# A change to a kernel

A Trainium2 kernel in raw Bass. Each change is traced through the code before it is run; then its result is given, and at the end why.

## The inputs

From the reference program:

~~~python
kernel_name = 'mk_conv_attn_hybrid_d2_conv_nhwc256_r4_748602'
~~~

The reference program's inputs, by name, type and shape:

~~~text
x: float32 [8, 16, 16, 64]
L0_conv_om_kernel: float32 [3, 3, 64, 27]
L0_conv_om_bias: float32 [27]
L0_conv_kernel: float32 [576, 64]
L0_conv_bias: float32 [1, 1, 1, 64]
L1_attn_ln_gamma: float32 [64]
L1_attn_ln_beta: float32 [64]
L1_attn_f_in_proj_w: float32 [256, 64]
L1_attn_f_conv_w: float32 [128, 1, 4]
L1_attn_f_conv_b: float32 [128]
L1_attn_f_x_proj_w: float32 [48, 128]
L1_attn_f_dt_proj_w: float32 [128, 16]
L1_attn_f_dt_proj_b: float32 [128]
L1_attn_f_A_log: float32 [128, 16]
L1_attn_f_D: float32 [128]
L1_attn_f_out_proj_w: float32 [64, 128]
L1_attn_b_in_proj_w: float32 [256, 64]
L1_attn_b_conv_w: float32 [128, 1, 4]
L1_attn_b_conv_b: float32 [128]
L1_attn_b_x_proj_w: float32 [48, 128]
L1_attn_b_dt_proj_w: float32 [128, 16]
L1_attn_b_dt_proj_b: float32 [128]
L1_attn_b_A_log: float32 [128, 16]
L1_attn_b_D: float32 [128]
L1_attn_b_out_proj_w: float32 [64, 128]
L1_ffn_W_gat: float32 [64, 16]
L1_ffn_att_src: float32 [4, 4]
L1_ffn_att_dst: float32 [4, 4]
L1_ffn_b_gat: float32 [16]
L1_ffn_ln_gamma: float32 [16]
L1_ffn_ln_beta: float32 [16]
L1_ffn_W1: float32 [4, 64, 128]
L1_ffn_b1: float32 [4, 128]
L1_ffn_W2: float32 [4, 128, 64]
L1_ffn_b2: float32 [4, 64]
L1_ffn_edge_index: int32 [2, 262144]
~~~

## The kernel

This version passes the check below. Parts that the changes do not touch are left out, as marked.

~~~python
from contextlib import ExitStack
import concourse.bass as bass
from concourse import mybir
P = 128
BATCH, HEIGHT, WIDTH, C = 8, 16, 16, 64
SEQ = HEIGHT * WIDTH
T = BATCH * SEQ
NT = T // P
K2 = 9
OM = 3 * K2
GROUPS = 32
DI, DS, DTR, TAPS = 128, 16, 16, 4
SEQP = SEQ + 2 * (TAPS - 1)
HALF = T // 2
# ... lines 15 to 23 left out
NPO = T // P
# ... lines 25 to 27 left out
HID = 2 * C
# ... lines 29 to 35 stand in the diff
ALU = mybir.AluOpType
# ... lines 37 to 49 left out
def program(nc, a, out):
    with ExitStack() as ctx:
        def sb(name, shape, dt=F32):
            return ctx.enter_context(nc.sbuf_tensor(name, shape, dt))
        def sem(name):
            return ctx.enter_context(nc.semaphore(name))
        ps = ctx.enter_context(nc.psum_tensor("ps", [P, 8, 512], F32))
        def banks(lo, n, parts=P):
            return ps[0:parts, lo:lo + n, :].rearrange("p b n -> p (b n)")
# ... lines 59 to 67 left out
        ident = sb("ident", [P, P])
# ... lines 69 to 79 left out
        sel = sb("sel", [96, 32], BF16)
        iota_j = sb("iota_j", [P, NPO])
        tiebreak = sb("tiebreak", [P, EXP, EXP])
        w_om = sb("w_om", [C, K2, OM])
# ... lines 84 to 99 stand in the diff
        w1 = sb("w1", [C, EXP, HID])
# ... lines 101 to 103 left out
        x_tok = sb("x_tok", [P, NT, C])
        st6 = sb("st6", [C, BATCH, 6])
# ... lines 106 to 111 left out
        lns = sb("lns", [P, 6, NT])
# ... lines 113 to 150 left out
        pause = sb("pause", [P, 4])
# ... lines 152 to 154 left out
        ar = Arena("arena", 26800)
# ... lines 156 to 159 left out
        s_t = [ar(2 * K2 * P).rearrange("p (n q) -> p n q", n=2 * K2) for _ in range(2)]
        xk = [ar(2 * K2 * C).rearrange("p (t n) -> p t n", t=2) for _ in range(2)]
        wy = ar(NT * K2 * HEIGHT).rearrange("p (t k y) -> p t k y", t=NT, k=K2)
        ar.top = 0
        src_i = ar(EPP, I32)
        dst_i = ar(EPP, I32)
# ... lines 166 to 174 stand in the diff
        loop_at = ar.top
        da = [ar(HALF) for _ in range(2)]
        hh = [ar(HALF) for _ in range(2)]
        gg = [ar(HALF) for _ in range(2)]
        x1_at = ar.top
# ... lines 180 to 192 stand in the diff
        pay = ar(CAP * 2 * W, BF16).rearrange("p (c h w) -> p c h w", c=CAP, h=2)
        key_tmp = look.rearrange("p c q -> p (c q)")[:, 0:EPP + CAP]
        ar.top = 0
        vt = ar(T, parts=C)
        v_tok, d_tok = (ar(NT * C).rearrange("p (t c) -> p t c", t=NT) for _ in range(2))
        assert ar.top <= x0_at + T
        ar.top = x0_at + 2 * T
# ... lines 200 to 204 left out
        ar.top = x1_at
        left_w = ar(HEADS * NPO * LW).rearrange("p (h j w) -> p h j w", h=HEADS, j=NPO)
        assert ar.top <= x1_at + T
        ar.top = x1_at + 2 * T
# ... lines 209 to 212 left out
        cmp1, cmp2 = (ar(NPO * EXP * EXP).rearrange("p (j a b) -> p j a b", j=NPO, a=EXP) for _ in range(2))
        br = Arena("arena2", 9216)
        xpad = br(3 * BATCH * (HEIGHT + 2) * WIDTH, parts=C).rearrange("p (s b y x) -> p s b y x", s=3, b=BATCH, x=WIDTH)
        wx = br(NT * K2 * WIDTH).rearrange("p (t k x) -> p t k x", t=NT, k=K2)
        br.top = 0
        own1 = br(CAP * P, BF16).rearrange("p (c q) -> p c q", c=CAP)
# ... lines 219 to 224 stand in the diff
        left_d = nc.dram_tensor("left_scratch", [1, P * (ROW + 1)], F32).ap()
        names = """x_in edge_in wconv_in gb_in wmamba_in cw_in wffn_in att_in pool_step const_ready dve_step act_step
            xt_ready stats_ready pair_ready var_ready std_ready xhat_ready om_ready off_ready abs_step
# ... lines 228 to 240 stand in the diff
        edge_v = a["edges"].rearrange("r (p e) -> r p e", p=P)
        @block.sync
        def _(sp):
            sp.dma_start(x_tok[:], a["x"].rearrange("(t p) c -> p t c", p=P)).then_inc(s["x_in"], 16)
            sp.dma_start(w_om[:], a["om_kernel"].rearrange("k c n -> c k n")).then_inc(s["wconv_in"], 16)
            sp.dma_start(b_om[:], a["om_bias"]).then_inc(s["wconv_in"], 16)
            sp.dma_start(w_cv[:], a["kernel"].rearrange("(k c) n -> c k n", c=C)).then_inc(s["wconv_in"], 16)
            sp.dma_start(b_cv[:], a["bias"]).then_inc(s["wconv_in"], 16)
# ... lines 249 to 266 stand in the diff
            sp.dma_start(w2[:], a["w2"].rearrange("e h n -> h e n")).then_inc(s["wffn_in"], 16)
            sp.dma_start(b2[:], a["b2"]).then_inc(s["wffn_in"], 16)
            sp.dma_start(att[:].rearrange("p a n -> p (a n)"), a["att"].to_broadcast([P, 2 * HE])).then_inc(s["att_in"], 16)
            sp.dma_start(rows16[:].rearrange("p a n -> p (a n)"), a["rows16"].to_broadcast([P, 3 * HE])).then_inc(s["att_in"], 16)
            sp.wait_ge(s["hist_ready"], 1)
            sp.dma_start(cnt_d.rearrange("g (h l) -> (g h) l", l=LO), hist_s[:]).then_inc(s["hist_out"], 16)
            sp.wait_ge(s["hist_out"], 16)
            sp.dma_start(cnt4[:], cnt_d.rearrange("g (p j) -> p g j", p=P)).then_inc(s["hist_back"], 16)
            sp.wait_ge(s["res_ready"], 1)
            sp.dma_start(res_d.rearrange("(t p) c -> p t c", p=P), x_tok[:]).then_inc(s["res_out"], 16)
            sp.wait_ge(s["res_out"], 16)
            sp.wait_ge(s["t1_ready"], NT)
            sp.dma_start(resb, res_d.rearrange("(p j) c -> p j c", p=P)).then_inc(s["res_back"], 16)
            sp.wait_ge(s["h_ready"], 1)
            sp.dma_start(tab_d.rearrange("(p j) r -> p j r", p=P), hrow[:]).then_inc(s["tab_out"], 16)
            sp.wait_ge(s["tab_out"], 16)
            sp.dma_start(last[:], tab_d[LAST:T, :].to_broadcast([P, ROW])).then_inc(s["last_in"], 16)
            sp.wait_ge(s["out_ready"], 1)
            sp.dma_start(out.rearrange("(p j) c -> p j c", p=P), t2).then_inc(s["out_done"], 16)
            sp.wait_ge(s["out_done"], 16)
        @block.gpsimd
        def _(g):
# ... lines 289 to 311 left out
            k(g.memset(sel[:], 0.0))
            for part in range(3):
                k(g.affine_select(out=sel[:], in_=sel[:], compare_op=ALU.not_equal, fill=1.0, base=-32 * part,
                                  pattern=[[-1, 32]], channel_multiplier=1))
# ... lines 316 to 326 stand in the diff
                with g.Fori(0, rounds) as r:
# ... lines 328 to 341 stand in the diff
        def _(pe):
            pe.wait_ge(s["const_ready"], 1)
            pe.wait_ge(s["x_in"], 16)
            for i in range(NT):
                m = pe.transpose(ps[0:C, i // 4, (i % 4) * P:(i % 4) * P + P], x_tok[:, i, :], ident[:])
            m.then_inc(s["xt_ready"], 1)
            pe.wait_ge(s["stats_ready"], 1)
            pe.matmul(ps[0:C, 4, 0:2 * BATCH], pairmat[:], ms[:].rearrange("p b s -> p (b s)"), start=True, stop=True).then_inc(s["pair_ready"], 1)
            pe.wait_ge(s["wconv_in"], 64)
            pe.wait_ge(s["xhat_ready"], BATCH)
# ... lines 352 to 359 left out
            def xk_part(b):
                for tau in range(2):
                    for hf in range(2):
# ... lines 363 to 365 left out
                        pe.matmul(ps[:, 7, 0:288], xpad[:, 1, b, 1 + 8 * tau:9 + 8 * tau, :].rearrange("p y x -> p (y x)"),
                                  w_cv[:].rearrange("p k n -> p (k n)")[:, 288 * hf:288 * hf + 288], start=True, stop=True).then_inc(s["xk_psum"], 1)
# ... lines 368 to 388 left out
            for i in range(NT):
# ... lines 390 to 392 left out
                for q in range(3):
# ... lines 394 to 396 left out
                    for v in range(6):
                        t = 6 * q + v
                        m = pe.transpose(ps[:, 2 * (n % 2) + v // 4, (v % 4) * P:(v % 4) * P + P],
                                         s_rows[:, t // 2, (t % 2) * P:(t % 2) * P + P], ident[:])
# ... lines 401 to 404 left out
                    hist_chunk(i // 2)
# ... lines 406 to 412 stand in the diff
                m = pe.matmul(ps[:, 5, 0:P], tri[:], own1[:, c, :], start=(c == 0), stop=(c == CAP - 1))
# ... lines 414 to 417 left out
                              start=(c == 0), stop=(c == CAP - 1))
# ... lines 419 to 490 stand in the diff
                for d in range(2):
                    m = pe.matmul(o, zs[d][:, j:T:NPO], o_w[d][:], start=(d == 0), stop=(d == 1))
# ... lines 493 to 526 left out
        def _(act):
# ... lines 528 to 532 left out
            f(wy, wy, ACT.Abs, bias=ph[:]).then_inc(s["abs_step"], 1)
            f(wx, wx, ACT.Abs, bias=pl[:]).then_inc(s["abs_step"], 1)
            act.wait_ge(s["abs_step"], 1)
            f(wy, wy, ACT.Relu, scale=-1.0, bias=1.0).then_inc(s["hat_ready"], 1)
            act.wait_ge(s["abs_step"], 2)
            f(wx, wx, ACT.Relu, scale=-1.0, bias=1.0).then_inc(s["hat_ready"], 1)
            f(msk[:], om[:, :, 2 * K2:OM], ACT.Sigmoid).then_inc(s["sig_ready"], 1)
            def xk_copy(b):
                for tau in range(2):
                    for hf in range(2):
# ... lines 543 to 546 left out
                        f(xk[b % 2][:, tau, 288 * hf:288 * hf + 288], ps[:, 7, 0:288], ACT.Copy).then_inc(s["xk_ready"], 1)
            for i in range(NT):
# ... lines 549 to 552 left out
                for q in range(3):
                    n = 3 * i + q
                    act.wait_ge(s["st_psum"], n + 1)
                    f(s_t[i % 2][:, 6 * q:6 * q + 6, :].rearrange("p n q -> p (n q)"), banks(2 * (n % 2), 2)[:, 0:6 * P], ACT.Copy).then_inc(s["st_ready"], 1)
            act.wait_ge(s["ln_var"], 1)
            f(lns[:, 4, :], lns[:, 3, :], ACT.Sqrt).then_inc(s["ln_std"], 1)
# ... lines 559 to 589 stand in the diff
                act.wait_ge(s["da_zero"], 2 + d)
                lo = 1 - d
                for hf in range(2):
                    blk, c0 = 2 * d + hf, hf * HALF
# ... lines 594 to 602 stand in the diff
            f(vt, banks(4, 4, C), ACT.Copy).then_inc(s["vt_ready"], 1)
            for n in range(4 * EXP):
# ... lines 605 to 608 left out
                f(hid[n % 2], ps[:, 6 + n % 2, :], ACT.Gelu, bias=b1[:, e:e + 1]).then_inc(s["hid_ready"], 1)
                if e == 0 and q:
                    act.wait_ge(s["eo_psum"], 4 * q)
                    f(eo[:, 4 * q - 4:4 * q].rearrange("p j e c -> p (j e c)"), banks(4 * ((q - 1) % 2), 2), ACT.Copy).then_inc(s["eo_read"], 1)
            act.wait_ge(s["eo_psum"], 4 * EXP)
            f(eo[:, 12:16].rearrange("p j e c -> p (j e c)"), banks(4, 2), ACT.Copy).then_inc(s["eo_read"], 1)
# ... lines 615 to 620 left out
            with act.If(rounds > 0):
                with act.Fori(0, rounds) as r:
                    with act.Fori(0, 8 * (P // LW)) as c:
                        n = r * (8 * (P // LW)) + c
                        act.wait_ge(s["left_e"], n + 1)
                        f(g1[:], g1[:], ACT.Exp).then_inc(s["left_exp"], 1)
                        f(left_w, left_w, ACT.Exp).then_inc(s["left_exp"], 1)
# ... lines 628 to 632 left out
        def _(v):
            k = Link(v, s["dve_step"])
            def bc(ap, axis, n):
                shape = list(ap.unsqueeze(axis).shape)
# ... lines 637 to 646 stand in the diff
            k(ts(pi_tmp[:, 1:2], iota_pi[:], 15, None, ALU.bitwise_and))
# ... lines 648 to 667 left out
            for b in range(BATCH):
                image = ps[0:C, b // 2, (b % 2) * SEQ:(b % 2) * SEQ + SEQ].rearrange("p (y x) -> p y x", x=WIDTH)
                for kx in (0, 2, 1):
                    lo, hi = max(0, 1 - kx), min(WIDTH, WIDTH + 1 - kx)
                    m = ts(xpad[:, kx, b, 1:1 + HEIGHT, lo:hi], image[:, :, lo + kx - 1:hi + kx - 1],
                           gnm[:, b, 0:1], gnv[:, 1, b:b + 1], ALU.subtract, ALU.mult)
                    if kx != 1:
# ... lines 675 to 683 stand in the diff
            v.wait_ge(s["edge_in"], 32)
# ... lines 685 to 687 left out
            k(stt(out=keys[:, 0:EPP], in0=e_tm2, scalar=float(T), in1=e_tmp, op0=ALU.mult, op1=ALU.add))
# ... lines 689 to 696 left out
            for i2 in range(2):
                tt(wy[:, i2:NT:2], bc(om[:, i2:NT:2, 0:2 * K2:2], 3, HEIGHT),
                   bc(iota_y[:, i2, :].rearrange("p (k y) -> p k y", k=K2), 1, BATCH), ALU.add).then_inc(s["off_ready"], 1)
            tt(wx, bc(om[:, :, 1:2 * K2:2], 3, WIDTH), bc(iota_x[:], 1, NT), ALU.add).then_inc(s["off_ready"], 1)
# ... lines 701 to 730 left out
            v.wait_ge(s["t1_ready"], NT)
            def norm(dst, src, diff, sq, st, n, width, out_sem):
                k(v.tensor_reduce(out=st[:, 0, :], in_=src, axis=AX, op=ALU.add))
                k(ts(st[:, 1, :], st[:, 0, :], 1.0 / width, None, ALU.mult))
                k(tt(diff, src, bc(st[:, 1, :], 2, width), ALU.subtract))
                k(tt(sq, diff, diff, ALU.mult))
                k(v.tensor_reduce(out=st[:, 2, :], in_=sq, axis=AX, op=ALU.add))
                ts(st[:, 3, :], st[:, 2, :], 1.0 / width, 1e-5, ALU.mult, ALU.add).then_inc(s["ln_var"], 1)
                v.wait_ge(s["ln_std"], n)
                k(v.reciprocal(st[:, 5, :], st[:, 4, :]))
                m = tt(dst, diff, bc(st[:, 5, :], 2, width), ALU.mult)
                if out_sem is None:
                    k(m)
                else:
# ... lines 745 to 753 stand in the diff
            for r in range(ROUNDS):
# ... lines 755 to 781 left out
            ts(nleft_i[0:1, 0:1], nleft_i[0:1, 1:2], 3, None, ALU.arith_shift_right).then_inc(s["left_known"], 1)
# ... lines 783 to 787 left out
            k(ts(jslot[:, 1, :], ell[:, 0, :], 1.0, 0.0, ALU.subtract, ALU.max))
            k(ts(jslot[:, 0, :], ell[:, 0, :], 0.5, -100.0, ALU.is_lt, ALU.mult))
            k(tt(jslot[:, 0, :], jslot[:, 0, :], ell_i[:, 2, :], ALU.add))
            stt(out=src_idx[:], in0=jslot[:, 1, :], scalar=16.0, in1=ell_i[:, 1, :], op0=ALU.mult, op1=ALU.add).then_inc(s["idx_ready"], 1)
# ... lines 792 to 799 stand in the diff
                k(tt(sp_c, sp_c, uu[d], ALU.add))
                tt(dtv[d], dtv[d], sp_c, ALU.add).then_inc(s["dt_ready"], 1)
                v.wait_ge(s["dt_ready"], d + 1)
                k(tt(uu[d], dtv[d], xs[d], ALU.mult))
# ... lines 804 to 836 stand in the diff
            norm(v_tok, t2, d_tok, v_tok, lns, 3, C, s["v_ready"])
# ... lines 838 to 874 left out
            def left_edges(n, c, at):
                done = [0]
                def step(ins):
                    done[0] += 1
                    ins.then_inc(s["left_step"], 1)
                    v.wait_ge(s["left_step"], at + done[0])
                step(v.tensor_copy(left_row[:, ROW:ROW + 1], m8[:, bass.ds(c, 1)]))
                step(ts(left_idx[:, 1:2], left_row[:, ROW:ROW + 1], -1.0, None, ALU.add))
                ts(left_idx[:, 0:1], left_idx[:, 1:2], LAST, None, ALU.bitwise_and).then_inc(s["left_idx_ready"], 1)
                v.wait_ge(s["left_in"], n * 16 + 16)
# ... lines 885 to 890 left out
                for q in range(P // LW):
# ... lines 892 to 904 left out
                    tt(flat(left_w), flat(left_w), bc(mc2, 2, LW), ALU.subtract).then_inc(s["left_e"], 1)
                    v.wait_ge(s["left_exp"], n * (2 * (P // LW)) + (2 * q + 2))
# ... lines 907 to 921 left out
            tt(flat(a_e), flat(b_e), bc(mc2, 2, W), ALU.subtract).then_inc(s["e_in"], 1)
# ... lines 923 to 938 left out
            with v.If(rounds > 0):
                with v.Fori(0, rounds) as r:
# ... lines 941 to 952 stand in the diff
            aggv = agg[:].rearrange("p j (h x) -> p h x j", h=HEADS)
# ... lines 954 to 956 left out
            norm(agg[:], agg[:], agg[:], atmp[:], gs[:], 4, HE, None)
# ... lines 958 to 968 left out
            tt(gate[:], sc[:], bc(gs[:, 0, :], 2, EXP), ALU.subtract).then_inc(s["ln_var"], 1)
# ... lines 970 to 976 left out
            k(tt(ev, ev, bc(gate[:].rearrange("p j e -> p (j e)"), 2, C), ALU.mult))
# ... lines 978 to 984 stand in the diff
        return np.ascontiguousarray(v)
    r = {
        "x": c(x).reshape(T, C), "om_kernel": c(w["L0_conv_om_kernel"]).reshape(K2, C, OM),
        "om_bias": c(w["L0_conv_om_bias"]).reshape(1, OM), "kernel": c(w["L0_conv_kernel"]),
        "bias": c(w["L0_conv_bias"]).reshape(1, C), "edges": c(w["L1_ffn_edge_index"]),
# ... lines 990 to 996 left out
    for p in ("f_", "b_"):
        def m(n):
            return np.asarray(w["L1_attn_" + p + n])
        r[p + "in_w"] = c(m("in_proj_w").T)
# ... lines 1001 to 1006 stand in the diff
# ... lines 1007 to 1018 left out
~~~

## The check

Each version is built for the chip and then run in the instruction-level simulator with its race detector on. The run must end, and the outputs must be finite and agree with the reference within bounds. A version can fail by a data race, a semaphore race, a deadlock, NaN or inf, wrong values, a read of memory that it has not written, or a refusal by the build. The simulator fills memory that was never written with NaN and refuses most reads of bytes that still belong to an earlier tile. The race detector takes semaphore waits and drains, with what follows from them, as order. Queue order serves between TensorE's matmuls and transposes, except in the row-tile case below; on another engine it does not order a compute instruction's write after an earlier compute instruction's read, whatever the distance. It also counts as data races, when nothing orders them, two engines on one PSUM bank and 32-partition quadrant, reads included; two matmuls from different row tiles of one tiling mode into one bank and quadrant; and two Pool instructions in which different Q7 cores both read or both write the same 16 partitions, the cores being counted from each operand's start partition. A wait on an engine's compute instruction covers its earlier compute instructions. Most reads of SBUF or PSUM bytes last written under another tensor's name are refused, padding included.

## Change 1, to the kernel above

~~~diff
--- before.py
+++ after.py
@@ -29,7 +29,7 @@
 LW = 32
 BIG = 1.0e30
 LEFT_COLUMN = 8 + (P // LW) * 33
-LEFT_ROUND = 2 + 8 * LEFT_COLUMN
+LEFT_ROUND = 4 + 8 * LEFT_COLUMN
 F32 = mybir.dt.float32
 BF16 = mybir.dt.bfloat16
 I32 = mybir.dt.int32
@@ -84,16 +84,17 @@
         b_om = sb("b_om", [1, OM])
         w_cv = sb("w_cv", [C, K2, C])
         b_cv = sb("b_cv", [1, C])
-        in_w = [sb(f"in_w{d}", [C, 2 * DI]) for d in range(2)]
-        w_tap = [sb(f"w_tap{d}", [C, TAPS, DI]) for d in range(2)]
+        in_w = [sb(f"in_w{d}", [P, 2 * DI]) for d in range(2)]
+        w_tap = [sb(f"w_tap{d}", [P, TAPS // 2, DI]) for d in range(2)]
         vec = [sb(f"vec{d}", [P, 3]) for d in range(2)]
         xp_w = [sb(f"xp_w{d}", [P, 96]) for d in range(2)]
-        xd_w = [sb(f"xd_w{d}", [P, DTR]) for d in range(2)]
+        xd_w = [sb(f"xd_w{d}", [DTR, DI]) for d in range(2)]
+        dt_w = [sb(f"dt_w{d}", [P, DI]) for d in range(2)]
         dp_w = [sb(f"dp_w{d}", [DTR, DI]) for d in range(2)]
         neg_a = [sb(f"neg_a{d}", [P, DS]) for d in range(2)]
         diag_d = [sb(f"diag_d{d}", [P, P]) for d in range(2)]
         o_w = [sb(f"o_w{d}", [P, C]) for d in range(2)]
-        gb = sb("gb", [C, 2])
+        gb = sb("gb", [P, 2])
         w_gat = sb("w_gat", [C, HE])
         att = sb("att", [P, 2, HE])
         rows16 = sb("rows16", [P, 3, HE])
@@ -166,9 +167,9 @@
         e_tmp = ar(EPP)
         e_tm2 = ar(EPP)
         e_int = ar(EPP, I32)
-        cw_b = [ar(TAPS * DI, parts=C).rearrange("p (k c) -> p k c", k=TAPS) for _ in range(2)]
+        cw_b = [ar(TAPS * DI).rearrange("p (k c) -> p k c", k=TAPS) for _ in range(2)]
         ar.top = 0
-        xnt = ar(BATCH * SEQP, parts=C).rearrange("p (b s) -> p b s", b=BATCH)
+        xnt = ar(BATCH * SEQP).rearrange("p (b s) -> p b s", b=BATCH)
         x0_at = ar.top
         xs, zs, dtv, uu = ([ar(T)] for _ in range(4))
         bc3 = [ar(T, BF16) for _ in range(2)]
@@ -180,13 +181,12 @@
         for x in (xs, zs, dtv, uu):
             x.append(ar(T))
         ar.top = loop_at
-        dtr = ar(T, parts=DTR)
         r1 = ar(T, parts=64)
         sp_t = ar(T)
-        ar.top = loop_at
         sp_c = ar(T)
         ar.top = x0_at
-        lnd, lsq, un, xn = (ar(NT * C).rearrange("p (t c) -> p t c", t=NT) for _ in range(4))
+        lnd, lsq, un = (ar(NT * C).rearrange("p (t c) -> p t c", t=NT) for _ in range(3))
+        xn = ar(NT * 2 * C).rearrange("p (t r c) -> p t r c", t=NT, r=2)
         ar.top = x1_at
         look = ar(CAP * P, BF16).rearrange("p (c q) -> p c q", c=CAP)
         slot1 = ar(CAP * W, BF16).rearrange("p (c w) -> p c w", c=CAP)
@@ -219,6 +219,8 @@
         resb = br(NPO * C).rearrange("p (j c) -> p j c", j=NPO)
         nb = br(W * ROW).rearrange("p (w r) -> p w r", w=W)
         t2 = br(NPO * C).rearrange("p (j c) -> p j c", j=NPO)
+        br.top = 0
+        cs = [br(HALF) for _ in range(2)]
         res_d = nc.dram_tensor("res_scratch", [T, C], F32).ap()
         tab_d = nc.dram_tensor("node_rows", [T, ROW], F32).ap()
         cnt_d = nc.dram_tensor("hist_scratch", [4, T], F32).ap()
@@ -228,13 +230,13 @@
             hat_ready sig_ready wx_ready s_ready st_psum st_ready xk_psum xk_ready conv_out t1_ready
             onehot_ready onehot_used hist_ready hist_out hist_back
             ln_var ln_std res_ready res_out res_back xn_ready xnt_psum xnt_ready taps_ready
-            xs_psum xs_ready z_psum z_ready dbc_psum hi_ready dtr_ready rest_ready mid_ready bc_ready dt_psum
-            sp_lin sp_step sp_ln dt_ready dt_free nega_ready diag_ready
+            xs_psum xs_ready z_psum z_ready dbc_psum hi_ready rest_ready mid_ready bc_ready dt_psum
+            sp_lin dtw_psum dtw_ready sp_step sp_ln dt_ready dt_free nega_ready diag_ready
             own_ready base_psum pay_ready ell_psum idx_ready left_psum left_count left_known
-            b_psum b_used c_psum c_used da_ready da_used g_ready g_used y_psum y_used da_zero yg_ready
+            b_psum b_used c_psum c_used da_ready scan_ready c_ready g_ready g_used da_zero yg_ready
             t2_psum t2_ready v_ready vt_psum vt_ready h_psum h_ready tab_out last_in nb_in e_in exp_ready
             hid_psum hid_ready hid_used eo_psum eo_read gate_ready
-            left_step left_idx_ready left_row_in left_key left_out left_in left_e left_exp out_ready out_done""".split()
+            left_step pause_step left_idx_ready left_row_in left_key left_out left_in left_e left_exp out_ready out_done""".split()
         s = {n: sem(n) for n in names}
         block = ctx.enter_context(nc.Block())
         PRE = ("f_", "b_")
@@ -249,18 +251,20 @@
             sp.dma_start(src_i, edge_v[0]).then_inc(s["edge_in"], 16)
             sp.dma_start(dst_i, edge_v[1]).then_inc(s["edge_in"], 16)
             for d, pre in enumerate(PRE):
-                sp.dma_start(cw_b[d], a[pre + "conv_w"].to_broadcast([C, TAPS * DI])
+                sp.dma_start(cw_b[d], a[pre + "conv_w"].to_broadcast([P, TAPS * DI])
                              .rearrange("p (k c) -> p k c", k=TAPS)).then_inc(s["cw_in"], 16)
-                sp.dma_start(in_w[d][:], a[pre + "in_w"]).then_inc(s["cw_in"], 16)
+                for r in range(2):
+                    sp.dma_start(in_w[d][C * r:C * r + C, :], a[pre + "in_w"]).then_inc(s["cw_in"], 16)
             for d, pre in enumerate(PRE):
                 sp.dma_start(vec[d][:], a[pre + "vec"]).then_inc(s["wmamba_in"], 16)
-                sp.dma_start(xd_w[d][:], a[pre + "xp_w"][:, 0:DTR]).then_inc(s["wmamba_in"], 16)
+                sp.dma_start(xd_w[d][:], a[pre + "xd_w"]).then_inc(s["wmamba_in"], 16)
                 for r in range(3):
                     sp.dma_start(xp_w[d][:, 32 * r:32 * r + 32], a[pre + "xp_w"][:, DTR:DTR + 2 * DS]).then_inc(s["wmamba_in"], 16)
                 sp.dma_start(dp_w[d][:], a[pre + "dp_w"]).then_inc(s["wmamba_in"], 16)
                 sp.dma_start(neg_a[d][:], a[pre + "a_log"]).then_inc(s["wmamba_in"], 16)
                 sp.dma_start(o_w[d][:], a[pre + "o_w"]).then_inc(s["wmamba_in"], 16)
-            sp.dma_start(gb[:], a["ln_gb"]).then_inc(s["gb_in"], 16)
+            for r in range(2):
+                sp.dma_start(gb[C * r:C * r + C, :], a["ln_gb"]).then_inc(s["gb_in"], 16)
             sp.dma_start(w_gat[:], a["w_gat"]).then_inc(s["wffn_in"], 16)
             sp.dma_start(w1[:], a["w1"].rearrange("e c n -> c e n")).then_inc(s["wffn_in"], 16)
             sp.dma_start(b1[:], a["b1"]).then_inc(s["wffn_in"], 16)
@@ -316,11 +320,20 @@
             k(g.memset(tiebreak[:], 1.0))
             g.affine_select(out=tiebreak[:], in_=tiebreak[:], compare_op=ALU.is_gt, fill=0.0, base=0,
                             pattern=[[1, EXP], [-1, EXP]], channel_multiplier=0).then_inc(s["const_ready"], 1)
+            for blk in range(4):
+                with g.Fori(0, DS // 2) as it:
+                    for e in range(2):
+                        n = it * 2 + (16 * blk + e)
+                        g.wait_ge(s["scan_ready"], n + 3)
+                        g.wait_ge(s["c_ready"], n + 2)
+                        g.wait_ge(s["g_used"], n + 1)
+                        g.tensor_tensor(gg[e], hh[e], cs[e], ALU.mult).then_inc(s["g_ready"], 1)
             g.wait_ge(s["tab_out"], 16)
             g.wait_ge(s["idx_ready"], 1)
             for w in range(W):
                 g.indirect_dma_start(out=nb[:, w, :], out_offset=None, in_=tab_d,
                                      in_offset=bass.IndirectOffsetOnAxis(ap=src_idx[:, w:w + 1], axis=0)).then_inc(s["nb_in"], 16)
+            g.sem_inc(s["pause_step"], 1)
             g.wait_ge(s["left_known"], 1)
             rounds = g.value_load(nleft_i[0:1, 0:1], min_val=0, max_val=EPP)
             with g.If(rounds > 0):
@@ -328,14 +341,17 @@
                     with g.Fori(0, 8) as c:
                         n = r * 8 + c
                         g.wait_ge(s["left_idx_ready"], n + 1)
-                        g.tensor_tensor(pause[:, 0:1], pause[:, 2:3], pause[:, 2:3], ALU.add)
+                        g.wait_ge(s["pause_step"], n * 3 + 1)
+                        g.tensor_tensor(pause[:, 0:1], pause[:, 2:3], pause[:, 2:3], ALU.add).then_inc(s["pause_step"], 1)
                         g.indirect_dma_start(out=left_row[:, 0:ROW], out_offset=None, in_=tab_d,
                                              in_offset=bass.IndirectOffsetOnAxis(ap=left_idx[:, 0:1], axis=0)).then_inc(s["left_row_in"], 16)
                         g.wait_ge(s["left_row_in"], n * 16 + 16)
-                        g.tensor_tensor(pause[:, 0:1], pause[:, 2:3], pause[:, 2:3], ALU.add)
+                        g.wait_ge(s["pause_step"], n * 3 + 2)
+                        g.tensor_tensor(pause[:, 0:1], pause[:, 2:3], pause[:, 2:3], ALU.add).then_inc(s["pause_step"], 1)
                         g.dma_start(left_d.rearrange("o (p r) -> (o p) r", p=P), left_row[:]).then_inc(s["left_out"], 16)
                         g.wait_ge(s["left_out"], n * 16 + 16)
-                        g.tensor_tensor(pause[:, 0:1], pause[:, 2:3], pause[:, 2:3], ALU.add)
+                        g.wait_ge(s["pause_step"], n * 3 + 3)
+                        g.tensor_tensor(pause[:, 0:1], pause[:, 2:3], pause[:, 2:3], ALU.add).then_inc(s["pause_step"], 1)
                         g.dma_start(left_all.rearrange("p e r -> p (e r)"), left_d.to_broadcast([P, P * (ROW + 1)])).then_inc(s["left_in"], 16)
                         g.wait_ge(s["left_in"], n * 16 + 16)
         @block.tensor
@@ -406,7 +422,7 @@
             conv_tail(NT - 1)
             pe.wait_ge(s["xn_ready"], 1)
             for i in range(NT):
-                m = pe.transpose(ps[0:C, i // 4, (i % 4) * P:(i % 4) * P + P], xn[:, i, :], ident[:])
+                m = pe.transpose(ps[:, i // 4, (i % 4) * P:(i % 4) * P + P], xn[:, i, :, :].rearrange("p r c -> p (r c)"), ident[:])
             m.then_inc(s["xnt_psum"], 1)
             pe.wait_ge(s["own_ready"], 1)
             for c in range(CAP):
@@ -419,72 +435,86 @@
             m.then_inc(s["ell_psum"], 1)
             pe.wait_ge(s["left_count"], 1)
             pe.transpose(ps[0:1, 7, 0:P], nleft[:, 0:1], ident[:]).then_inc(s["left_psum"], 1)
-            pe.wait_ge(s["xnt_ready"], 1)
-            pe.wait_ge(s["taps_ready"], 2)
+            pe.wait_ge(s["xnt_ready"], 2)
+            pe.wait_ge(s["taps_ready"], 4)
+            pe.wait_ge(s["wmamba_in"], 2 * 8 * 16)
             pe.wait_ge(s["left_known"], 1)
             for d in range(2):
-                if d:
-                    pe.wait_ge(s["left_known"], 1)
-                    pe.wait_ge(s["hi_ready"], d)
-                    pe.wait_ge(s["rest_ready"], d)
-                for q in range(4):
-                    for t in range(TAPS):
-                        shift = t if d == 0 else 2 * (TAPS - 1) - t
-                        m = pe.matmul(ps[:, q, :], w_tap[d][:, t, :], xnt[:, 2 * q:2 * q + 2, shift:shift + SEQ],
-                                      start=(t == 0), stop=(t == TAPS - 1))
-                m.then_inc(s["xs_psum"], 1)
-                if d:
-                    pe.wait_ge(s["sp_lin"], 2 * d)
-                else:
+                pe.matmul(ps[:, 7, DI * d:DI * d + DI], xd_w[d][:], dp_w[d][:], start=True, stop=True).then_inc(s["dtw_psum"], 1)
+            for d in range(2):
+                for hf in range(2):
+                    if d:
+                        pe.wait_ge(s["rest_ready"], 2 * d - 1 + hf)
+                    for q in (2 * hf, 2 * hf + 1):
+                        for j in range(TAPS // 2):
+                            shift = 2 * j if d == 0 else TAPS + 1 - 2 * j
+                            m = pe.matmul(ps[:, q, :], w_tap[d][:, j, :], xnt[:, 2 * q:2 * q + 2, shift:shift + SEQ],
+                                          start=(j == 0), stop=(j == TAPS // 2 - 1))
+                    m.then_inc(s["xs_psum"], 1)
+                if d == 0:
                     pe.wait_ge(s["idx_ready"], 1)
-                for q in range(4):
-                    m = pe.matmul(ps[:, 4 + q, :], in_w[d][:, DI:2 * DI], xnt[:, 2 * q:2 * q + 2, TAPS - 1:TAPS - 1 + SEQ],
-                                  start=True, stop=True)
-                m.then_inc(s["z_psum"], 1)
-                pe.wait_ge(s["xs_ready"], d + 1)
-                for q in range(4):
-                    m = pe.matmul(ps[0:96, q, :], xp_w[d][:], xs[d][:, 512 * q:512 * q + 512], start=True, stop=True)
-                pe.wait_ge(s["z_ready"], d + 1)
-                for q in range(4):
-                    m = pe.matmul(ps[0:DTR, 4 + q, :], xd_w[d][:], xs[d][:, 512 * q:512 * q + 512], start=True, stop=True)
-                m.then_inc(s["dbc_psum"], 1)
-                pe.wait_ge(s["dtr_ready"], d + 1)
-                for q in range(4):
-                    m = pe.matmul(ps[:, 4 + q, :], dp_w[d][:], dtr[:, 512 * q:512 * q + 512], start=True, stop=True)
-                m.then_inc(s["dt_psum"], 1)
+                    pe.wait_ge(s["dtw_ready"], 2)
+                for hf in range(2):
+                    if d:
+                        pe.wait_ge(s["sp_lin"], 2 * d - 1 + hf)
+                    for q in (2 * hf, 2 * hf + 1):
+                        m = pe.matmul(ps[:, 4 + q, :], in_w[d][0:C, DI:2 * DI], xnt[0:C, 2 * q:2 * q + 2, TAPS - 1:TAPS - 1 + SEQ],
+                                      start=True, stop=True)
+                    m.then_inc(s["z_psum"], 1)
+                for hf in range(2):
+                    pe.wait_ge(s["xs_ready"], 2 * d + hf + 1)
+                    for q in (2 * hf, 2 * hf + 1):
+                        m = pe.matmul(ps[0:96, q, :], xp_w[d][:], xs[d][:, 512 * q:512 * q + 512], start=True, stop=True)
+                    m.then_inc(s["dbc_psum"], 1)
+                for hf in range(2):
+                    pe.wait_ge(s["z_ready"], 2 * d + hf + 1)
+                    for q in (2 * hf, 2 * hf + 1):
+                        m = pe.matmul(ps[:, 4 + q, :], dt_w[d][:], xs[d][:, 512 * q:512 * q + 512], start=True, stop=True)
+                    m.then_inc(s["dt_psum"], 1)
+            def rows(d, hf, i0, n, e):
+                pe.wait_ge(s["b_used"], n + 1)
+                for q in range(2):
+                    m = pe.matmul(ps[:, 6 * e + q, :], sel[:, i0].to_broadcast([96, P]),
+                                  bc3[d][0:96, hf * HALF + 512 * q:hf * HALF + 512 * q + 512], start=True, stop=True)
+                m.then_inc(s["b_psum"], 1)
+            def rows_c(d, hf, i0, n):
+                pe.wait_ge(s["c_ready"], n + 1)
+                for q in range(2):
+                    m = pe.matmul(ps[:, 2 + q, :], sel[:, i0].to_broadcast([96, P]),
+                                  bc3[d][0:96, hf * HALF + 512 * q:hf * HALF + 512 * q + 512], start=True, stop=True)
+                m.then_inc(s["c_psum"], 1)
+            def add_state(n, e):
+                pe.wait_ge(s["g_ready"], n + 3)
+                for q in range(2):
+                    m = pe.matmul(ps[:, 4 + q, :], ident[:], gg[e][:, 512 * q:512 * q + 512], start=False, stop=True, skip_group_check=True)
+                m.then_inc(s["g_used"], 1)
+            def first_rows(blk):
+                d, hf = blk // 2, blk % 2
+                for e in range(2):
+                    rows(d, hf, slice(e, e + 1), 16 * blk + e, e)
+                    rows_c(d, hf, slice(DS + e, DS + e + 1), 16 * blk + e)
             pe.wait_ge(s["sp_lin"], 4)
-            pe.wait_ge(s["rest_ready"], 2)
+            pe.wait_ge(s["rest_ready"], 4)
             pe.wait_ge(s["diag_ready"], 2)
-            for d in range(2):
-                pe.wait_ge(s["bc_ready"], d + 1)
-                for hf in range(2):
-                    blk, c0 = 2 * d + hf, hf * HALF
-                    if blk:
-                        pe.wait_ge(s["yg_ready"], blk)
-                    for q in range(2):
-                        pe.matmul(ps[:, 4 + q, :], diag_d[d][:], xs[d][:, c0 + 512 * q:c0 + 512 * q + 512], start=True, stop=True)
-                    with pe.Fori(0, DS // 2) as it:
-                        for e in range(2):
-                            n = it * 2 + (16 * blk + e)
-                            pe.wait_ge(s["b_used"], n + 1)
-                            for q in range(2):
-                                m = pe.matmul(ps[:, q, :], sel[:, bass.ds(it * 2 + e, 1)].to_broadcast([96, P]),
-                                              bc3[d][0:96, c0 + 512 * q:c0 + 512 * q + 512], start=True, stop=True)
-                            m.then_inc(s["b_psum"], 1)
-                            pe.wait_ge(s["g_ready"], n + 1)
-                            for q in range(2):
-                                m = pe.matmul(ps[:, 2 + q, :], sel[:, bass.ds(it * 2 + (DS + e), 1)].to_broadcast([96, P]),
-                                              bc3[d][0:96, c0 + 512 * q:c0 + 512 * q + 512], start=True, stop=True)
-                            m.then_inc(s["c_psum"], 1)
-                            if e:
-                                pe.wait_ge(s["g_ready"], n + 1)
-                                for q in range(2):
-                                    m = pe.matmul(ps[:, 4 + q, :], ident[:], gg[0][:, 512 * q:512 * q + 512], start=False, stop=True, skip_group_check=True)
-                                m.then_inc(s["g_used"], 1)
-                        pe.wait_ge(s["g_ready"], it * 2 + (16 * blk + 3))
-                        for q in range(2):
-                            m = pe.matmul(ps[:, 4 + q, :], ident[:], gg[1][:, 512 * q:512 * q + 512], start=False, stop=True, skip_group_check=True)
-                        m.then_inc(s["g_used"], 1)
+            pe.wait_ge(s["bc_ready"], 2)
+            first_rows(0)
+            for blk in range(4):
+                d, hf = blk // 2, blk % 2
+                if blk:
+                    pe.wait_ge(s["yg_ready"], blk)
+                for q in range(2):
+                    c0 = hf * HALF + 512 * q
+                    pe.matmul(ps[:, 4 + q, :], diag_d[d][:], xs[d][:, c0:c0 + 512], start=True, stop=True)
+                with pe.Fori(0, DS // 2 - 1) as it:
+                    for e in range(2):
+                        n = it * 2 + (16 * blk + e)
+                        rows(d, hf, bass.ds(it * 2 + (2 + e), 1), n + 2, e)
+                        rows_c(d, hf, bass.ds(it * 2 + (DS + 2 + e), 1), n + 2)
+                        add_state(n, e)
+                if blk < 3:
+                    first_rows(blk + 1)
+                for e in range(2):
+                    add_state(16 * blk + DS - 2 + e, e)
             pe.wait_ge(s["yg_ready"], 4)
             for j in range(NPO):
                 o = ps[:, 0 + j // 8, C * (j % 8):C * (j % 8) + C]
@@ -559,31 +589,40 @@
             act.wait_ge(s["ln_var"], 2)
             f(lns[:, 4, :], lns[:, 3, :], ACT.Sqrt).then_inc(s["ln_std"], 1)
             act.wait_ge(s["xnt_psum"], 1)
-            act.wait_ge(s["gb_in"], 16)
+            act.wait_ge(s["gb_in"], 32)
             act.wait_ge(s["da_zero"], 1)
-            f(xnt[:, :, TAPS - 1:TAPS - 1 + SEQ], banks(0, 4, C).rearrange("p (b s) -> p b s", b=BATCH), ACT.Identity,
-              scale=gb[:, 0:1], bias=gb[:, 1:2]).then_inc(s["xnt_ready"], 1)
+            for r in range(2):
+                rr = slice(C * r, C * r + C)
+                f(xnt[rr, :, TAPS - 1 - r:TAPS - 1 - r + SEQ], ps[rr, 0:4, :].rearrange("p b n -> p (b n)").rearrange("p (b s) -> p b s", b=BATCH),
+                  ACT.Identity, scale=gb[rr, 0:1], bias=gb[rr, 1:2]).then_inc(s["xnt_ready"], 1)
             act.wait_ge(s["wmamba_in"], 2 * 8 * 16)
             for d in range(2):
                 f(neg_a[d][:], neg_a[d][:], ACT.Exp).then_inc(s["nega_ready"], 1)
             for d in range(2):
-                act.wait_ge(s["xs_psum"], d + 1)
-                f(xs[d], banks(0, 4), ACT.Silu, bias=vec[d][:, 0:1]).then_inc(s["xs_ready"], 1)
-                act.wait_ge(s["z_psum"], d + 1)
-                f(zs[d], banks(4, 4), ACT.Silu).then_inc(s["z_ready"], 1)
-                act.wait_ge(s["dbc_psum"], d + 1)
+                act.wait_ge(s["dtw_psum"], d + 1)
+                f(dt_w[d][:], ps[:, 7, DI * d:DI * d + DI], ACT.Copy).then_inc(s["dtw_ready"], 1)
+            for d in range(2):
+                cols = [slice(HALF * hf, HALF * hf + HALF) for hf in range(2)]
+                for hf in range(2):
+                    act.wait_ge(s["xs_psum"], 2 * d + hf + 1)
+                    f(xs[d][:, cols[hf]], banks(2 * hf, 2), ACT.Silu, bias=vec[d][:, 0:1]).then_inc(s["xs_ready"], 1)
+                for hf in range(2):
+                    act.wait_ge(s["z_psum"], 2 * d + hf + 1)
+                    f(zs[d][:, cols[hf]], banks(4 + 2 * hf, 2), ACT.Silu).then_inc(s["z_ready"], 1)
+                for hf in range(2):
+                    act.wait_ge(s["dbc_psum"], 2 * d + hf + 1)
+                    f(bc3[d][0:96, cols[hf]], banks(2 * hf, 2, 96), ACT.Copy).then_inc(s["hi_ready"], 1)
                 if d:
                     act.wait_ge(s["dt_ready"], d)
-                f(dtr, banks(4, 4, DTR), ACT.Copy).then_inc(s["dtr_ready"], 1)
-                f(bc3[d][0:96, :], banks(0, 4, 96), ACT.Copy).then_inc(s["hi_ready"], 1)
-                act.wait_ge(s["dt_psum"], d + 1)
-                f(dtv[d], banks(4, 4), ACT.Relu, bias=vec[d][:, 1:2]).then_inc(s["sp_step"], 1)
-                f(sp_t, banks(4, 4), ACT.Abs, bias=vec[d][:, 1:2]).then_inc(s["sp_lin"], 2)
+                for hf in range(2):
+                    act.wait_ge(s["dt_psum"], 2 * d + hf + 1)
+                    f(dtv[d][:, cols[hf]], banks(4 + 2 * hf, 2), ACT.Relu, bias=vec[d][:, 1:2]).then_inc(s["sp_step"], 1)
+                    f(sp_t[:, cols[hf]], banks(4 + 2 * hf, 2), ACT.Abs, bias=vec[d][:, 1:2]).then_inc(s["sp_lin"], 1)
                 act.wait_ge(s["sp_lin"], 2 * d + 2)
                 f(sp_t, sp_t, ACT.Exp, scale=-1.0).then_inc(s["sp_step"], 1)
-                act.wait_ge(s["sp_step"], 2 * d + 2)
+                act.wait_ge(s["sp_step"], 3 * d + 3)
                 f(uu[d], sp_t, ACT.Ln, bias=1.0).then_inc(s["sp_ln"], 1)
-                act.wait_ge(s["rest_ready"], d + 1)
+                act.wait_ge(s["rest_ready"], 2 * d + 2)
                 f(bc3[d][0:64, :], r1, ACT.Copy).then_inc(s["mid_ready"], 1)
             for d in range(2):
                 act.wait_ge(s["dt_ready"], d + 1)
@@ -594,9 +633,13 @@
                     src = dtv[d][:, c0:c0 + HALF].rearrange("p (b s) -> p b s", s=SEQ)[:, :, lo:lo + SEQ - 1]
                     with act.Fori(0, DS // 2) as it:
                         for e in range(2):
-                            act.wait_ge(s["da_used"], it * 2 + (16 * blk + e + 1))
+                            n = it * 2 + (16 * blk + e)
+                            act.wait_ge(s["scan_ready"], n + 1)
                             f(da[e].rearrange("p (b s) -> p b s", s=SEQ)[:, :, lo:lo + SEQ - 1], src, ACT.Exp,
                               scale=neg_a[d][:, bass.ds(it * 2 + e, 1)]).then_inc(s["da_ready"], 1)
+                            act.wait_ge(s["c_psum"], n + 1)
+                            act.wait_ge(s["g_ready"], n + 1)
+                            f(cs[e], banks(2, 2), ACT.Copy).then_inc(s["c_ready"], 1)
             act.wait_ge(s["ln_var"], 3)
             f(lns[:, 4, :], lns[:, 3, :], ACT.Sqrt).then_inc(s["ln_std"], 1)
             act.wait_ge(s["vt_psum"], 1)
@@ -637,10 +680,11 @@
                 shape[axis] = n
                 return ap.unsqueeze(axis).to_broadcast(shape)
             tt, ts, stt = v.tensor_tensor, v.tensor_scalar, v.scalar_tensor_tensor
-            v.sem_inc(s["b_used"], 1)
-            v.sem_inc(s["g_ready"], 1)
+            v.sem_inc(s["b_used"], 2)
+            v.sem_inc(s["c_ready"], 1)
+            v.sem_inc(s["g_ready"], 2)
             v.sem_inc(s["g_used"], 2)
-            v.sem_inc(s["da_used"], 2)
+            v.sem_inc(s["scan_ready"], 2)
             v.memset(pause[:], 0.0)
             v.wait_ge(s["const_ready"], 1)
             k(ts(pi_tmp[:, 0:1], iota_pi[:], 4, None, ALU.arith_shift_right))
@@ -675,9 +719,11 @@
                         k.go(m)
                 m.then_inc(s["xhat_ready"], 1)
             k.wait()
-            v.wait_ge(s["cw_in"], 64)
+            v.wait_ge(s["cw_in"], 96)
             for d in range(2):
-                tt(w_tap[d][:], bc(in_w[d][:, 0:DI], 1, TAPS), cw_b[d], ALU.mult).then_inc(s["taps_ready"], 1)
+                for r in range(2):
+                    rr, tap = slice(C * r, C * r + C), (r if d == 0 else 1 - r)
+                    tt(w_tap[d][rr], bc(in_w[d][rr, 0:DI], 1, TAPS // 2), cw_b[d][rr, tap:TAPS:2, :], ALU.mult).then_inc(s["taps_ready"], 1)
             v.wait_ge(s["wmamba_in"], 2 * 8 * 16)
             for d in range(2):
                 ts(diag_d[d][:], ident[:], vec[d][:, 2:3], None, ALU.mult).then_inc(s["diag_ready"], 1)
@@ -745,9 +791,16 @@
                     m.then_inc(out_sem, 1)
             norm(un, x_tok[:], lnd, lsq, lns, 1, C, None)
             tt(x_tok[:], x_tok[:], un, ALU.add).then_inc(s["res_ready"], 1)
-            norm(xn, un, lnd, lsq, lns, 2, C, s["xn_ready"])
-            k(v.memset(xnt[:, :, 0:TAPS - 1], 0.0))
-            v.memset(xnt[:, :, TAPS - 1 + SEQ:SEQP], 0.0).then_inc(s["da_zero"], 1)
+            norm(xn[:, :, 0, :], un, lnd, lsq, lns, 2, C, None)
+            v.tensor_copy(xn[:, :, 1, :], xn[:, :, 0, :]).then_inc(s["xn_ready"], 1)
+            for r in range(2):
+                rr = slice(C * r, C * r + C)
+                k(v.memset(xnt[rr, :, 0:TAPS - 1 - r], 0.0))
+                m = v.memset(xnt[rr, :, TAPS - 1 - r + SEQ:SEQP], 0.0)
+                if r:
+                    m.then_inc(s["da_zero"], 1)
+                else:
+                    k(m)
             v.wait_ge(s["nega_ready"], 2)
             for d in range(2):
                 k(ts(neg_a[d][:], neg_a[d][:], -1.0, None, ALU.mult))
@@ -792,8 +845,10 @@
             k(tt(pen[:], bc(jslot[:, 0, :], 1, NPO), bc(iota_j[:], 2, W), ALU.is_equal))
             k(ts(pen[:], pen[:], 1.0, BIG, ALU.subtract, ALU.mult))
             for d in range(2):
-                v.wait_ge(s["hi_ready"], d + 1)
-                tt(r1, banks(0, 4, 64), bc3[d][0:64, :], ALU.subtract).then_inc(s["rest_ready"], 1)
+                for hf in range(2):
+                    cols = slice(HALF * hf, HALF * hf + HALF)
+                    v.wait_ge(s["hi_ready"], 2 * d + hf + 1)
+                    tt(r1[:, cols], banks(2 * hf, 2, 64), bc3[d][0:64, cols], ALU.subtract).then_inc(s["rest_ready"], 1)
                 v.wait_ge(s["sp_ln"], d + 1)
                 k(ts(sp_c, sp_t, 1.0, 1.0, ALU.add, ALU.subtract))
                 k(tt(sp_c, sp_t, sp_c, ALU.subtract))
@@ -804,33 +859,38 @@
                 v.wait_ge(s["mid_ready"], d + 1)
                 tt(bc3[d][0:32, :], r1[0:32, :], bc3[d][0:32, :], ALU.subtract).then_inc(s["bc_ready"], 1)
                 v.wait_ge(s["bc_ready"], d + 1)
-            for d in range(2):
+            def no_decay(d):
                 first = 0 if d == 0 else SEQ - 1
+                k(v.memset(da[0].rearrange("p (b s) -> p b s", s=SEQ)[:, :, first:first + 1], 0.0))
+                v.memset(da[1].rearrange("p (b s) -> p b s", s=SEQ)[:, :, first:first + 1], 0.0).then_inc(s["da_zero"], 1)
+            def scan_state(blk, n, e):
+                d, c0 = blk // 2, (blk % 2) * HALF
+                v.wait_ge(s["b_psum"], n + 1)
+                v.wait_ge(s["g_ready"], n + 1)
+                tt(hh[e], uu[d][:, c0:c0 + HALF], banks(6 * e, 2), ALU.mult).then_inc(s["b_used"], 1)
+                v.wait_ge(s["da_ready"], n + 1)
+                v.wait_ge(s["b_used"], n + 3)
+                o, x0, x1 = hh[e], da[e], hh[e]
+                if d:
+                    o, x0, x1 = o[:, ::-1], x0[:, ::-1], x1[:, ::-1]
+                v.tensor_tensor_scan(o, x0, x1, 0.0, ALU.mult, ALU.add).then_inc(s["scan_ready"], 1)
+            def gated(blk):
+                d, c0 = blk // 2, (blk % 2) * HALF
+                v.wait_ge(s["g_used"], 16 * blk + 18)
+                tt(zs[d][:, c0:c0 + HALF], zs[d][:, c0:c0 + HALF], banks(4, 2), ALU.mult).then_inc(s["yg_ready"], 1)
+            no_decay(0)
+            for blk in range(4):
+                if blk == 2:
+                    v.wait_ge(s["scan_ready"], 34)
+                    no_decay(1)
                 for e in range(2):
-                    m = v.memset(da[e].rearrange("p (b s) -> p b s", s=SEQ)[:, :, first:first + 1], 0.0)
-                    if e:
-                        m.then_inc(s["da_zero"], 1)
-                    else:
-                        k(m)
-                for hf in range(2):
-                    blk, c0 = 2 * d + hf, hf * HALF
-                    with v.Fori(0, DS // 2) as it:
-                        for e in range(2):
-                            n = it * 2 + (16 * blk + e)
-                            v.wait_ge(s["b_psum"], n + 1)
-                            tt(hh[e], uu[d][:, c0:c0 + HALF], banks(0, 2), ALU.mult).then_inc(s["b_used"], 1)
-                            v.wait_ge(s["da_ready"], n + 1)
-                            v.wait_ge(s["b_used"], n + 2)
-                            o, x0, x1 = hh[e], da[e], hh[e]
-                            if d:
-                                o, x0, x1 = o[:, ::-1], x0[:, ::-1], x1[:, ::-1]
-                            v.tensor_tensor_scan(o, x0, x1, 0.0, ALU.mult, ALU.add).then_inc(s["da_used"], 1)
-                            v.wait_ge(s["c_psum"], n + 1)
-                            v.wait_ge(s["g_used"], n + 1)
-                            v.wait_ge(s["da_used"], n + 3)
-                            tt(gg[e], hh[e], banks(2, 2), ALU.mult).then_inc(s["g_ready"], 1)
-                    v.wait_ge(s["g_used"], 16 * blk + 18)
-                    tt(zs[d][:, c0:c0 + HALF], zs[d][:, c0:c0 + HALF], banks(4, 2), ALU.mult).then_inc(s["yg_ready"], 1)
+                    scan_state(blk, 16 * blk + e, e)
+                if blk:
+                    gated(blk - 1)
+                with v.Fori(0, DS // 2 - 1) as it:
+                    for e in range(2):
+                        scan_state(blk, it * 2 + (16 * blk + 2 + e), e)
+            gated(3)
             v.wait_ge(s["t2_psum"], 1)
             v.wait_ge(s["res_back"], 16)
             k(tt(t2.rearrange("p j c -> p (j c)"), resb.rearrange("p j c -> p (j c)"), banks(0, 2), ALU.add))
@@ -941,12 +1001,12 @@
                     ls = s["left_step"]
                     v.max(out=m8[:], in_=keys[:]).then_inc(ls, 1)
                     v.wait_ge(ls, r * LEFT_ROUND + 1)
-                    v.memset(pause[:, 1:2], 0.0)
+                    v.memset(pause[:, 1:2], 0.0).then_inc(ls, 1)
                     v.match_replace(out=keys[:], in_to_replace=m8[:], in_values=keys[:], imm_value=0.0).then_inc(ls, 1)
-                    v.wait_ge(ls, r * LEFT_ROUND + 2)
-                    v.memset(pause[:, 1:2], 0.0)
+                    v.wait_ge(ls, r * LEFT_ROUND + 3)
+                    v.memset(pause[:, 1:2], 0.0).then_inc(ls, 1)
                     with v.Fori(0, 8) as c:
-                        at = r * LEFT_ROUND + c * LEFT_COLUMN + 2
+                        at = r * LEFT_ROUND + c * LEFT_COLUMN + 4
                         left_edges(r * 8 + c, c, at)
             k(ts(den[:], den[:], 1e-16, None, ALU.add))
             k(v.reciprocal(den[:], den[:]))
@@ -978,7 +1038,7 @@
             k(v.tensor_reduce(out=d_tok, in_=eo.rearrange("p j e c -> p j c e"), axis=AX, op=ALU.add))
             tt(t2, t2, d_tok, ALU.add).then_inc(s["out_ready"], 1)
 INS = ["x", "om_kernel", "om_bias", "kernel", "bias", "edges", "ln_gb", "w_gat", "att", "rows16", "w1", "b1", "w2", "b2"] + [
-    p + n for p in ("f_", "b_") for n in ("in_w", "conv_w", "vec", "xp_w", "dp_w", "a_log", "o_w")]
+    p + n for p in ("f_", "b_") for n in ("in_w", "conv_w", "vec", "xp_w", "xd_w", "dp_w", "a_log", "o_w")]
 def laid_out(x, **w):
     import numpy as np
     def c(v):
@@ -1001,6 +1061,7 @@
         r[p + "conv_w"] = c(m("conv_w")[:, 0, :].T).reshape(1, TAPS * DI)
         r[p + "vec"] = c(np.stack([m("conv_b"), m("dt_proj_b"), m("D")], 1))
         r[p + "xp_w"] = c(m("x_proj_w").T)
+        r[p + "xd_w"] = c(m("x_proj_w")[0:DTR])
         r[p + "dp_w"] = c(m("dt_proj_w").T)
         r[p + "a_log"] = c(m("A_log"))
         r[p + "o_w"] = c(m("out_proj_w").T)
~~~

### Trace

1. The hunks in order.
- LEFT_ROUND goes from 2 to 4 + 8 * LEFT_COLUMN.
- `in_w`, `w_tap`, `gb` span 128 partitions. `xd_w` becomes [16, 128] and `dt_w` is new.
- Arena: `cw_b` and `xnt` are full height, `dtr` is gone, `sp_c` gets its own place, `xn` has two copies.
- `cs` is put at arena2 offset 0.
- Semaphores `dtw_psum`, `dtw_ready`, `scan_ready`, `c_ready`, `pause_step` are new.
- DMAs: `in_w` and `gb` twice, `xd_w` from a new input.
- Pool: it multiplies `hh` by `cs` into `gg`; the pause instructions increment and wait.
- PE: full-height transposes, two-tap convolution, dt weights in bank 7, halves of the banks, rows in banks 0-1, 6-7 and 2-3, accumulation in 4-5.
- ACT: two shifted `xnt` copies, `dt_w` copies, half-size activations, `cs` copies.
- DVE: initial counts, taps by halves, `xn` copy, `xnt` padding, scan loop without the product, left-round increments.
- Host: `xd_w` is added to INS and to the dictionary.

2. Arena space. `xnt` takes 8 * 262 = 2096 words. Four [T] tiles reach 10288 and two bf16 `bc3` reach 12336 = `loop_at`. `da`, `hh`, `gg` add 6144, giving `x1_at` = 18480, and four more tiles reach 26672, below 26800. `r1`, `sp_t`, `sp_c` are 3 * 2048 = 6144 and end exactly at 18480. `xn` covers 5168 to 7216, over `zs[0]` and `dtv[0]`. Those are first written after matmuls that follow the `xn` transposes in PE order and `xnt_ready`. This closes.

3. DMA counts. `cw_in`: per direction one `cw_b` and two `in_w`, 6 * 16 = 96, matching `v.wait_ge(s["cw_in"], 96)`. `wmamba_in`: vec, xd, three xp, dp, neg_a, o make 8 per direction, matching 2 * 8 * 16. `gb_in`: 32. All match.

4. Are the paired taps right? For d=0, lower rows carry tap 2j and upper rows tap 2j+1. The upper copy starts at column 2 where the lower starts at 3, so upper[s] = lower[s+1]. At shift 2j both taps read the wanted column. For d=1 the old shift was 6-t. Lower rows carry t=2j+1 and need 5-2j; upper rows carry t=2j and need 6-2j = (5-2j)+1. The code uses TAPS+1-2j = 5-2j. Padding on upper rows is 0:2 and 258:262, so every column read, up to 5+255=260, is written. `tap:TAPS:2` yields two entries for tap 0 or 1. `taps_ready` reaches 4 and `xnt_ready` 2, as awaited. Correct.

5. Is `dt_w` the right product? `xd_w` [16,128] as stationary and `dp_w` [16,128] as moving give [input channel, output channel]. Multiplying `xs` by it as stationary gives the old dt. Values hold.

6. Ordering of bank 7. PE runs, for d=0 then d=1, `pe.matmul(ps[:, 7, DI * d:DI * d + DI], ...)` with `.then_inc(s["dtw_psum"], 1)`. There is no wait between the two. The first writes columns 0:128 and makes the count 1. The second writes columns 128:256 and makes it 2. Each takes 128 fp32 columns of the same 2 KiB bank, on all four quadrants.
ACT runs `act.wait_ge(s["dtw_psum"], d + 1)` and then `f(dt_w[d][:], ps[:, 7, DI * d:DI * d + DI], ACT.Copy)`. At d=0 the wait is for 1, met by the first matmul alone. The copy then reads bank 7, quadrants 0 to 3.

7. Does anything order the second matmul against that first copy? A wait on 1 covers the first matmul and earlier ones, not the later one. In the other direction, PE's first wait on ACT after them is `pe.wait_ge(s["dtw_ready"], 2)`, placed after both matmuls and the xs matmuls. `wmamba_in`, `left_known` and `taps_ready` precede both matmuls. ACT's `nega_ready` exponentials come before its copy and do not wait on PE. So neither access is ordered. Disjoint columns do not help: the Trainium skill's PSUM page says a TensorE write and a ScalarE read collide in one bank and quadrant even at disjoint columns. The check counts this pair as a race. ACT is also likely to be parked at the wait already, since PE first waits for `left_known`. The finding stands.

8. Scan counters, n counted over 64. `scan_ready` starts at 2; Pool waits n+3, so scan n is done. `c_ready` starts at 1; Pool waits n+2, so copy n is done. `g_used` starts at 2; Pool waits n+1, so add n-2 has freed `gg[e]`. ACT rewrites `cs[e]` after `g_ready` n+1, that is product n-2. PE rewrites row banks after `b_used` n+1, that is multiply n-2. DVE's `b_used` n+3 covers its own multiply. For n=0, 30 and 63 the relations are the same.

9. Is there a cycle at a block end? In `first_rows(2)`, n=33 needs `c_ready` 34, which is copy 32. That needs `da_zero` 3, set after `scan_ready` 34 (scans 0 to 31). Scan 31 needs `g_ready` 32, products 0 to 29, and product 29 needs `g_used` 30, adds 0 to 27. PE has done adds 0 to 29 before `first_rows(2)`. No cycle. `gated(blk-1)` waits 16*blk+2 on `g_used`, reached by PE's last two adds before its `yg_ready` wait.

10. Pause counts. `pause_step` begins with one increment and gains 3 per column: waits are 3n+1, 3n+2, 3n+3, each the exact value. `left_step` gains 4 per round before the columns, waits at +1 and +3, and `at` starts at +4. The second memset writes a pause column already written by the first; the wait at +3 covers the first. Consistent.

11. `cs` covers arena2 words 0 to 2048. `own1` takes 64 * CAP words, and `resb`, still needed after `t2_psum`, follows it. CAP is on a left-out line, so whether `cs` touches `resb` stays open. Which bank holds the ell sums is also on a left-out line. Neither is used for the verdict.

12. Weighing. The arithmetic, counts and loop cycles close. The fault is in bank 7: the second dt-weight matmul is unordered with ACT's first copy, on every schedule, and it comes before the scan loop where the step 11 question would matter. The forecast is a data race by PSUM bank conflict.

Verdict before the run: it fails with a data race (chance of passing: 6 in 100).

### Result

The version failed with a data race.

~~~text
PsumBankConflict: PSUM bank conflict (core 0): Activation READ(ps) and the earlier PE WRITE(ps) both use PSUM bank 7, partitions 0-31, and nothing orders them: the earlier instruction is PE instruction #2980 and engine Activation is only synchronized with PE instructions through #2979.
Prior Instruction I-3628 :  PE Matmult out=[dt.float32@ps_set+3712:[[4096, 128], [1, 128]]] in=[dt.float32@dp_w1_set:[[128, 16], [1, 128]], dt.float32@xd_w1_set:[[128, 16], [1, 128]]] start_tensor_calc=True stop_tensor_calc=True tile_size=(32, 128) tile_position=(0, 0)  update:S[dtw_psum]++1
Current Instruction I-4398 : ACT Activation wait:S[dtw_psum]>=1 out=[dt.float32@dt_w0_set:[[128, 128], [1, 128]]] in=[dt.float32@ps_set+3584:[[4096, 128], [1, 128]], 0, 1, 0] func=ActivationFunctionType.Copy  update:S[dtw_ready]++1
~~~

## Trying a fix

Step 7 found this. PE #2980 is the d=1 matmul, reading `dp_w1` and `xd_w1`, at `ps_set+3712`. The ACT copy into `dt_w0` at 3584 waits for `dtw_psum` 1, covering only #2979. Its wait must count both matmuls, since they share bank 7.

~~~diff
--- before.py
+++ after.py
@@ -600,5 +600,5 @@
                 f(neg_a[d][:], neg_a[d][:], ACT.Exp).then_inc(s["nega_ready"], 1)
             for d in range(2):
-                act.wait_ge(s["dtw_psum"], d + 1)
+                act.wait_ge(s["dtw_psum"], 2)
                 f(dt_w[d][:], ps[:, 7, DI * d:DI * d + DI], ACT.Copy).then_inc(s["dtw_ready"], 1)
             for d in range(2):
~~~

Both bank 7 matmuls now precede either copy, and PE already waits for `dtw_ready` 2 before its next write there. No cycle arises: PE issues both matmuls without waiting for a copy, and the final count of `dtw_psum` is 2. The printed scan counts close. What remains is whether `cs` reaches `resb`, which depends on the left-out CAP, and the left-out bank of the ell sums; these keep some doubt. Chance of passing: 79 in 100.

The patched version passed the check.

The patched version passes, so the wait for 2 cures the fault, and no second fault shows in the simulator; it was not run on a chip. It gives up only the overlap of the first copy with the second matmul, which one bank does not allow. The change is kept whole. The forecast's doubts about CAP and the bank of the ell sums rested on left-out lines; the check found no fault there.

## Why change 1 failed

The deciding rule is that two engines may not use one bank and quadrant unordered, even at disjoint columns. The check states it, and the Trainium skill's page "PSUM — Partial Sum Buffer" gives the same for the hardware. Before the change the product of `xd_w` and `dp_w` was not formed in bank 7, and the matmul groups of this phase raised their count on the last matmul (`m.then_inc(s["dt_psum"], 1)`), so ACT read after the whole group.

On a chip. The same skill page reports error `PSUM_COLLISION` and mostly wrong read data when such accesses overlap in time. Whether they overlap here is not run.

The trace in hindsight. The forecast was right, and by the real cause. Steps 6 and 7 decided it, and both hold. The arena sums (12336, 18480, 26672), the DMA counts (96, 256, 32) and the block-end chain in step 9 recount the same. Step 7's remark that ACT is "likely to be parked at the wait already" is a guess about timing and was not needed. Step 11 left `cs` against `resb`, and the bank of the ell sums, open on left-out lines. The patched version differs only in the wait and passes, so in the simulator neither is a fault.

To carry over. When several matmuls write columns of one PSUM bank on the same quadrants and another engine reads them piece by piece, check that each read is ordered against every one of those matmuls: it waits for the last of them, or the later ones wait for the read. A count that covers only the read's own columns leaves the bank shared.
